# A change to a kernel

A Trainium2 kernel in raw Bass. Each change is traced through the code before it is run; then its result is given, and at the end why.

## The inputs

From the reference program:

~~~python
kernel_name = 'mk_audio_tower_d1_tok_audfeat256_r4_84e5c6'
~~~

The reference program's inputs, by name, type and shape:

~~~text
x: float32 [32, 256, 64]
L0_tok_w: float32 [64]
L0_tok_b: float32 [1]
L0_attn_Wq: float32 [64, 64]
L0_attn_bq: float32 [64]
L0_attn_Wk: float32 [64, 64]
L0_attn_bk: float32 [64]
L0_attn_Wv: float32 [64, 64]
L0_attn_bv: float32 [64]
L0_attn_Wo: float32 [64, 64]
L0_attn_bo: float32 [64]
L0_ffn_gamma: float32 [64]
L0_ffn_beta: float32 [64]
L0_ffn_Wr: float32 [64, 8]
L0_ffn_br: float32 [8]
L0_ffn_W1: float32 [8, 64, 128]
L0_ffn_b1: float32 [8, 128]
L0_ffn_W2: float32 [8, 128, 64]
L0_ffn_b2: float32 [8, 64]
~~~

## The kernel

This version passes the check below. Parts that the changes do not touch are left out, as marked.

~~~python
import concourse.bass as bass
from concourse import mybir
from concourse.alu_op_type import AluOpType as ALU
from contextlib import ExitStack
def audio_tower_kernel(
    nc: bass.Bass,
    x: bass.AP,
    tok_w: bass.AP,
    tok_b: bass.AP,
    Wq: bass.AP,
    bq: bass.AP,
    Wk: bass.AP,
    bk: bass.AP,
    Wv: bass.AP,
    bv: bass.AP,
    Wo: bass.AP,
    bo: bass.AP,
    gamma: bass.AP,
    beta: bass.AP,
    Wr: bass.AP,
    br: bass.AP,
    W1: bass.AP,
# ... lines 23 to 26 left out
):
    fp32 = mybir.dt.float32
    bf16 = mybir.dt.bfloat16
    ACT = mybir.ActivationFunctionType
    AX = mybir.AxisListType
    B, N, D = x.shape
    S = out.shape[1]
    P = 128
    T = N // P
    R = 2
    Q = S // R
    NE, HID = W1.shape[0], W1.shape[2]
    UB = 4
    UNITS = B // UB
    TU = UB * T
    C = 2 * S
    G = 4
    MB = 3
    VX = D + 2
    SCALE = float(D) ** -0.5
    EPS = 1e-5
    STAT = 6
    x_rows = x.rearrange("b (p t) d -> p b (t d)", t=T)
    out_rows = out.rearrange("b (p r) d -> p b (r d)", r=R)
    mixd = nc.dram_tensor("mixd", (UNITS, 2 * NE, C), fp32).ap()
    scored = nc.dram_tensor("scored", (UNITS, UB * N), fp32).ap()
    rdend = nc.dram_tensor("rdend", (UNITS, 2 * G, Q), fp32).ap()
    rstd2d = nc.dram_tensor("rstd2d", (UNITS, 2 * G, Q), fp32).ap()
    ctx = ExitStack()
    with ctx:
        def sb(name, shape, dt=fp32):
            return ctx.enter_context(nc.sbuf_tensor(name, shape, dt))
        def sem(name):
            return ctx.enter_context(nc.semaphore(name))
        ident = sb("ident", [P, P])
        block_mean = sb("block_mean", [P, P])
        center = sb("center", [P, P])
        ones2 = sb("ones2", [P, 32])
        one_col = sb("one_col", [P, 1])
        eps_col = sb("eps_col", [P, 1])
        tie = sb("tie", [P, 3, P])
        row_no = sb("row_no", [P, S])
        neg_half = sb("neg_half", [P, TU])
        falling = sb("falling", [Q, NE])
        tok_row = sb("tok_row", [1, D + 1])
        one_row = sb("one_row", [1, P])
        wb_bc = sb("wb_bc", [P, D + 1])
        w_bc, b_col = wb_bc[:, 0:D], wb_bc[:, D:D + 1]
        bo_col = sb("bo_col", [P, 1])
        wq_nat = sb("wq_nat", [D, 2, D])
        wk_nat = sb("wk_nat", [D, 2, D])
        wv_nat = sb("wv_nat", [D, 2, D])
        wo_nat = sb("wo_nat", [D, D])
        flat = sb("flat", [D, D])
        neg_mean = sb("neg_mean", [D, 3])
        w_cen = [sb(f"w_cen{i}", [D, 2, D]) for i in range(3)]
        woT = sb("woT", [D, D])
        bq_raw = sb("bq_raw", [P, 1])
        bq_col = sb("bq_col", [P, 1])
        bk_col = sb("bk_col", [P, 1])
        bv_col = sb("bv_col", [D, 1])
        wq_bd = sb("wq_bd", [P, P])
        wk_bd = sb("wk_bd", [P, P])
        wv_x = sb("wv_x", [P, VX])
        vbias = sb("vbias", [Q, VX])
        gamma_col = sb("gamma_col", [P, 1])
        beta_col = sb("beta_col", [D, 1])
        wr_raw = sb("wr_raw", [P, NE])
        wr_bd = sb("wr_bd", [P, 4, NE])
        lgw = sb("lgw", [P, Q])
        br_bc = sb("br_bc", [Q, NE])
        br_eff = sb("br_eff", [Q, 2, NE])
        w1_raw = sb("w1_raw", [P, NE, HID])
        w1_g = sb("w1_g", [P, NE, HID])
        b1_nat = sb("b1_nat", [NE, HID])
        b1_T = sb("b1_T", [HID, NE])
        b1_eff = sb("b1_eff", [HID, NE])
        w2_sb = sb("w2_sb", [HID, NE, D])
        b2_nat = sb("b2_nat", [NE, 2 * D])
        b2_col = sb("b2_col", [P, NE])
        X = sb("X", [P, B, T * D])
        xw = [sb(f"xw{i}", [P, TU, D]) for i in range(2)]
        score = [sb(f"score{i}", [P, TU]) for i in range(3)]
        scoreT = sb("scoreT", [TU, P])
        expneg = sb("expneg", [P, TU])
        one_plus = [sb(f"one_plus{i}", [P, TU]) for i in range(2)]
        stat = [sb(f"stat{i}", [P, TU, STAT]) for i in range(2)]
        apart = sb("apart", [P, TU])
        apart2 = sb("apart2", [P, TU])
        inner = sb("inner", [P, TU])
        plus2 = sb("plus2", [P, TU])
        eps_g = sb("eps_g", [P, TU])
        outer = sb("outer", [P, TU])
        inner16 = sb("inner16", [P, TU])
        spread4 = sb("spread4", [P, TU])
        inv = sb("inv", [P, TU])
        XZ = [sb(f"XZ{i}", [P, TU, D]) for i in range(2)]
        gate = [sb(f"gate{i}", [P, TU]) for i in range(2)]
        srow = [sb(f"srow{i}", [P, UB, N]) for i in range(2)]
        ahead = sb("ahead", [P, TU, N], bf16)
        pick = [sb(f"pick{i}", [P, TU, S]) for i in range(2)]
        H = sb("H", [P, UNITS, C])
        zT = [sb(f"zT{i}", [P, C]) for i in range(2)]
        qT = sb("qT", [P, 2, S])
        kT = sb("kT", [P, 2, S])
        v = [sb(f"v{i}", [Q, 2, 2, R, VX]) for i in range(2)]
        nmax = [sb(f"nmax{i}", [Q, 2 * R]) for i in range(2)]
        E = [sb(f"E{i}", [Q, 2, R, S]) for i in range(2)]
        den = [sb(f"den{i}", [Q, 2, 2, R]) for i in range(2)]
        rden_qk = sb("rden_qk", [Q, 2 * G])
        rdenT = sb("rdenT", [2 * G, Q])
        rdbc = sb("rdbc", [P, C])
        ET = [sb(f"ET{i}", [Q, 2, R * S]) for i in range(2)]
        OT = sb("OT", [P, C])
        attn = sb("attn", [P, C])
        sq2 = sb("sq2", [P, C])
        wide2 = sb("wide2", [P, Q])
        veps2 = sb("veps2", [Q, 2 * G])
        rstd2 = sb("rstd2", [Q, 2 * G])
        rstd2T = sb("rstd2T", [2 * G, Q])
        rbc2 = sb("rbc2", [P, C])
        uT = sb("uT", [P, UNITS, C])
        lg = sb("lg", [Q, 2 * G, NE])
        is1 = sb("is1", [Q, 2 * G, NE])
        pr1 = sb("pr1", [Q, 2 * G, NE])
        top2 = sb("top2", [Q, 2 * G])
        is2 = sb("is2", [Q, 2 * G, NE])
        pr2 = sb("pr2", [Q, 2 * G, NE])
        sel2 = sb("sel2", [Q, 2 * G, NE])
        gap = sb("gap", [Q, 2 * G])
        tanh = sb("tanh", [Q, 2 * G])
        lean = sb("lean", [Q, 2 * G, NE])
        mix = sb("mix", [Q, 2 * G, NE])
        mT = sb("mT", [2 * G * NE, Q])
        mb = [sb(f"mb{i}", [P, NE, C]) for i in range(MB)]
        hid = [sb(f"hid{i}", [HID, 2, C]) for i in range(4)]
        ye = [sb(f"ye{i}", [P, C]) for i in range(4)]
        acc = [sb(f"acc{i}", [P, C]) for i in range(4)]
        warm = sb("warm", [HID, 1])
        y = [sb(f"y{i}", [Q, 2, 2, R, D]) for i in range(4)]
        PD = [ctx.enter_context(nc.psum_tensor(f"PD{i}", [P, 2, 512], fp32)) for i in range(4)]
        z_ps = hT_ps = OT_ps = PD[0][:, 0, 0:C]
        tie_ps = PD[0][:, 1, 0:3 * P]
        rank_ps = [PD[0][:, 1, 3 * P + TU * i:3 * P + TU * (i + 1)] for i in range(2)]
        qk_ps, ET_ps = PD[1][:, :, 0:2 * S], PD[1][0:Q, :, 0:R * S]
        S_ps, v_ps = [PD[1 + i][0:Q, :, 0:R * S] for i in range(2)], PD[2][0:Q, :, 0:2 * R * VX]
        scoreT_ps = PD[2][0:TU, 0, 0:P]
        bank2 = [u % 2 if u < UNITS - 2 else 1 for u in range(UNITS)]
        c2_ps = [PD[3][:, b, 0:C] for b in bank2]
        var2_ps = [PD[3][0:Q, b, C:C + 2 * G] for b in bank2]
        wide2_ps = [PD[3][:, b, C:C + Q] for b in bank2]
        rstd2T_ps = [PD[3][0:2 * G, b, C:C + Q] for b in bank2]
        rdenT_ps = [PD[3][0:2 * G, (u + 1) % 2, C:C + Q] for u in range(UNITS - 1)] + [PD[0][0:2 * G, 0, C:C + Q]]
        hid_ps = [PD[2], PD[1]]
        y_ps = [PD[3][:, 0, 0:C], PD[0][:, 0, 0:C]]
        mT_ps = PD[0][0:2 * G * NE, 1, 0:Q]
        back_ps = PD[3][0:Q, 1, :]
        last_ps = [PD[3][0:Q, 1, 0:2 * P], PD[2][0:Q, 0, 0:2 * P]]
        line0_ps = PD[1][:, :, :]
        wb_ps = PD[2][:, 1, 0:D + 1]
        ssum = PD[0][:, 1, 504:504 + TU]
        def scratch(i):
            return PD[0][0:Q, 1, i * 64:(i + 1) * 64].rearrange("p (g e) -> p g e", e=NE)
        sel1_s, lg2_s, both_s, diff_s = (scratch(i) for i in range(1, 5))
        lg_ps = PD[0][0:Q, 1, 344:344 + P]
        lgw_ps = [PD[1 if n <= 1 else 2][:, 0, C:C + Q] for n in range(UNITS)]
        top1_s, pm1_s, pm2_s = (PD[0][0:Q, 1, 320 + 8 * i:328 + 8 * i] for i in range(3))
        fall_s, rden, rden_q = (PD[0][0:Q, 1, 480 + 8 * i:488 + 8 * i] for i in range(3))
        wqT_ps, wkT_ps, woT_ps = PD[3][:, 0, 0:D], PD[3][:, 0, D:2 * D], PD[3][0:D, 0, 2 * D:3 * D]
        wv_ps, bv_ps = PD[3][:, 1, 0:D], PD[3][0:Q, 1, D:2 * D]
        w1b_ps, b1_ps, b2_ps, wrb_ps = (PD[3][:, 1, 2 * D + NE * i:2 * D + NE * (i + 1)] for i in range(4))
        wrb_ps = wrb_ps[0:Q]
        x_in = [sem(f"x_in{i}") for i in range(UNITS)]
        tok_in, wbp_ok, wb_ok, w2_in = sem("tok_in"), sem("wbp_ok"), sem("wb_ok"), sem("w2_in")
        attn_in, ffn_in, w1_in, late_in = sem("attn_in"), sem("ffn_in"), sem("w1_in"), sem("late_in")
        w_in, bo_in, flat_ok, cen_ok = sem("w_in"), sem("bo_in"), sem("flat_ok"), sem("cen_ok")
        N_ATTN, N_FFN, N_W1, N_LATE = 8, 6, 2, 3
        pool_prep, pe_prep, act_prep, dve_prep = sem("pool_prep"), sem("pe_prep"), sem("act_prep"), sem("dve_prep")
        xw0_ok, line0_ok = sem("xw0_ok"), sem("line0_ok")
        xw_ok, sc_ok, scoreTp_ok, scoreT_ok, scored_ok = (
            sem("xw_ok"), sem("sc_ok"), sem("scoreTp_ok"), sem("scoreT_ok"), sem("scored_ok"))
        plus_ok = sem("plus_ok")
        expneg_ok, gate_ok, xg_ok, cmp_ok, pick_ok = sem("expneg_ok"), sem("gate_ok"), sem("xg_ok"), sem("cmp_ok"), sem("pick_ok")
        srow_in = [sem(f"srow_in{i}") for i in range(2)]
        hTp_ok, hT_ok = sem("hTp_ok"), sem("hT_ok")
        stat_ok, spread_ok, inv_ok, xz_ok, zp_ok, z_ok = (
            sem("stat_ok"), sem("spread_ok"), sem("inv_ok"), sem("xz_ok"), sem("zp_ok"), sem("z_ok"))
        xz0_ok = sem("xz0_ok")
        SPREAD = 8
        qkp_ok, vp_ok, q_ok, k_ok, v_ok = sem("qkp_ok"), sem("vp_ok"), sem("q_ok"), sem("k_ok"), sem("v_ok")
        S_ok, max_ok, exp_ok, ETp_ok, ET_ok, OTp_ok, OT_ok = (
            sem("S_ok"), sem("max_ok"), sem("exp_ok"), sem("ETp_ok"), sem("ET_ok"), sem("OTp_ok"), sem("OT_ok"))
        rd_step, rdenTp_ok, rdenT_ok, rdend_ok, rd_in, attn_ok, h1_ok = (
            sem("rd_step"), sem("rdenTp_ok"), sem("rdenT_ok"), sem("rdend_ok"), sem("rd_in"), sem("attn_ok"), sem("h1_ok"))
        wide2p_ok, wide2_ok = sem("wide2p_ok"), sem("wide2_ok")
        c2p_ok, sq2_ok, var2p_ok, veps2_ok, rstd2_ok = sem("c2p_ok"), sem("sq2_ok"), sem("var2p_ok"), sem("veps2_ok"), sem("rstd2_ok")
        rstd2Tp_ok, rstd2T_ok, rstd2d_ok, rb2_in, u_ok = (
            sem("rstd2Tp_ok"), sem("rstd2T_ok"), sem("rstd2d_ok"), sem("rb2_in"), sem("u_ok"))
        lgw_ok = sem("lgw_ok")
        lgp_ok, top, tanh_ok, mTp_ok, mT_ok, mixd_ok = (
            sem("lgp_ok"), sem("top"), sem("tanh_ok"), sem("mTp_ok"), sem("mT_ok"), sem("mixd_ok"))
        mb_in = [[sem(f"mb_in{i}_{h}") for h in range(2)] for i in range(MB)]
        TOP = 17
        hidp_ok, hid_ok, yp_ok, ye_ok, acc_ok = sem("hidp_ok"), sem("hid_ok"), sem("yp_ok"), sem("ye_ok"), sem("acc_ok")
        backp_ok, y_ok, ye63_ok = sem("backp_ok"), sem("y_ok"), sem("ye63_ok")
        stored = [sem(f"stored{i}") for i in range(4)]
        last_ok, last_y_ok = [sem(f"last_ok{i}") for i in range(2)], sem("last_y_ok")
        block = ctx.enter_context(nc.Block())
        K = UNITS * NE
        def unit(s, lag):
            return s - lag if 0 <= s - lag < UNITS else None
        def tile(u):
            return slice(u * UB, (u + 1) * UB)
        def cols(pr, qt=0, n=1):
            c0 = pr * S + qt * Q
            return slice(c0, c0 + n * Q)
        halves = [slice(p * D, (p + 1) * D) for p in range(2)]
        def load_x(queue, u):
            queue.dma_start(X[:, tile(u), :], x_rows[:, tile(u), :]).then_inc(x_in[u], 16)
        def load_x0(queue, half):
            bs = slice(half * UB // 2, (half + 1) * UB // 2)
            queue.dma_start(X[:, bs, :], x_rows[:, bs, :]).then_inc(x_in[0], 16)
        def read_mix(queue, n, half):
            queue.wait_ge(mixd_ok, 16 * (n + 1))
            if n >= MB:
                queue.wait_ge(ye_ok, NE * (n - MB + 1))
            e0, e1 = half * NE // 2, (half + 1) * NE // 2
            for i, p in enumerate(halves):
                queue.dma_start(mb[n % MB][p, e0:e1, :].rearrange("p e c -> p (e c)"),
                                mixd[n, i * NE + e0:i * NE + e1, :].rearrange("e c -> (e c)").partition_broadcast(D))\
                    .then_inc(mb_in[n % MB][half], 16)
        def store_last(queue, done, pr):
            queue.wait_ge(done, UNITS if pr == 0 else 1)
            b0 = (UNITS - 1) * UB + 2 * pr
            queue.dma_start(out_rows[:, b0:b0 + 2, :],
                            y[3][:, pr, :, :, :].rearrange("q p r d -> q p (r d)")).then_inc(stored[3], 16)
        @block.sync
        def _(sp):
            sp.dma_start(tok_row[:, 0:D], tok_w.unsqueeze(0)).then_inc(tok_in, 16)
            load_x0(sp, 0)
            load_x(sp, 1)
            sp.dma_start(wo_nat[:, :], Wo).then_inc(attn_in, 16)
            for p in halves:
                sp.dma_start(bq_raw[p, :], bq.unsqueeze(1)).then_inc(attn_in, 16)
                sp.dma_start(bk_col[p, :], bk.unsqueeze(1)).then_inc(attn_in, 16)
            sp.dma_start(bv_col[:, :], bv.unsqueeze(1)).then_inc(attn_in, 16)
            sp.dma_start(vbias[:, D:D + 1], bq[0:1].partition_broadcast(Q)).then_inc(attn_in, 16)
            sp.dma_start(vbias[:, D + 1:VX], bk[0:1].partition_broadcast(Q)).then_inc(attn_in, 16)
            def write_scores(u):
                sp.wait_ge(scoreT_ok, u)
                sp.dma_start(scored[u].rearrange("(g p) -> g p", p=P), scoreT[:, :]).then_inc(scored_ok, 16)
            def read_scores(u):
                sp.wait_ge(scored_ok, 16 * u)
                if u >= 3:
                    sp.wait_ge(cmp_ok, TU * (u - 1))
                sp.dma_start(srow[u % 2][:, :, :].rearrange("p b n -> p (b n)"), scored[u].partition_broadcast(P))\
                    .then_inc(srow_in[u % 2], 16)
            def spread(dst, line, done):
                for i, p in enumerate(halves):
                    sp.dma_start(dst[p, :], line[i * G:(i + 1) * G, :].rearrange("g q -> (g q)").partition_broadcast(D))\
                        .then_inc(done, 16)
            def write_den(u):
                sp.wait_ge(rdenT_ok, u + 1)
                sp.dma_start(rdend[u], rdenT[:, :]).then_inc(rdend_ok, 16)
            def read_den(u):
                sp.wait_ge(rdend_ok, 16 * (u + 1))
                if u >= 1:
                    sp.wait_ge(attn_ok, u)
                spread(rdbc, rdend[u], rd_in)
            def write_std2(u):
                sp.wait_ge(rstd2T_ok, u + 1)
                sp.dma_start(rstd2d[u], rstd2T[:, :]).then_inc(rstd2d_ok, 16)
            def read_std2(u):
                sp.wait_ge(rstd2d_ok, 16 * (u + 1))
                if u >= 1:
                    sp.wait_ge(u_ok, u)
                spread(rbc2, rstd2d[u], rb2_in)
            def write_mix(n):
                sp.wait_ge(mT_ok, n + 1)
                sp.dma_start(mixd[n].rearrange("r (g q) -> g r q", g=G), mT[:, :]).then_inc(mixd_ok, 16)
            def store(n):
                sp.wait_ge(y_ok, n + 1)
                sp.dma_start(out_rows[:, tile(n), :],
                             y[n % 4][:, :, :, :, :].rearrange("q a p r d -> q (a p) (r d)")).then_inc(stored[n % 4], 16)
# ... lines 311 to 369 left out
        def _(pool):
            pool.wait_ge(dve_prep, 1)
            pool.affine_select(out=tie[:, 0, :], in_=tie[:, 0, :], compare_op=ALU.is_gt, fill=0.0, base=1,
                               pattern=[[-1, P]], channel_multiplier=1).then_inc(pool_prep, 1)
            pool.affine_select(out=tie[:, 1:3, :], in_=tie[:, 1:3, :], compare_op=ALU.is_gt, fill=0.0, base=0,
                               pattern=[[0, 2], [-1, P]], channel_multiplier=1).then_inc(pool_prep, 1)
            pool.iota(row_no[:, :], pattern=[[1, R], [R, Q]], base=0, channel_multiplier=0,
                      allow_small_or_imprecise_dtypes=True).then_inc(pool_prep, 1)
            pool.affine_select(out=ident[:, :], in_=ident[:, :], compare_op=ALU.not_equal, fill=1.0,
                               base=0, pattern=[[-1, P]], channel_multiplier=1).then_inc(pool_prep, 1)
            pool.iota(falling[:, :], pattern=[[-1, NE]], base=NE, channel_multiplier=0,
                      allow_small_or_imprecise_dtypes=True).then_inc(pool_prep, 1)
            pool.wait_ge(wb_ok, 1)
            def weigh(u):
                pool.wait_ge(x_in[u], 16)
                if u >= 2:
                    pool.wait_ge(sc_ok, 2 * (u - 2) + 1)
                pool.tensor_tensor(xw[u % 2][:, :, :], X[:, tile(u), :].rearrange("p b (t d) -> p (b t) d", d=D),
                                   w_bc[:, None, :].to_broadcast([P, TU, D]), ALU.mult).then_inc(xw_ok, 1)
            def apply_gate(u):
                pool.wait_ge(gate_ok, u + 1)
                pool.wait_ge(xz_ok, u + 1)
                if u >= 1:
                    pool.wait_ge(xw_ok, u)
                x_u = X[:, tile(u), :].rearrange("p b (t d) -> p (b t) d", d=D)
                pool.tensor_tensor(x_u, x_u, gate[u % 2][:, :, None].to_broadcast([P, TU, D]), ALU.mult).then_inc(xg_ok, 1)
# ... lines 396 to 427 left out
            def inverse_std2(u):
                pool.wait_ge(veps2_ok, u + 1)
                if u >= 1:
                    pool.wait_ge(rstd2Tp_ok, u)
                pool.tensor_tensor(rstd2[:, :], veps2[:, :], neg_half[0:Q, :], ALU.pow).then_inc(rstd2_ok, 1)
            def scale_out(u):
                pool.wait_ge(OT_ok, u + 1)
                pool.wait_ge(rd_in, 32 * (u + 1))
                if u >= 1:
                    pool.wait_ge(h1_ok, u)
                pool.tensor_tensor(attn[:, :], OT[:, :], rdbc[:, :], ALU.mult).then_inc(attn_ok, 1)
            def residual(u):
                pool.wait_ge(attn_ok, u + 1)
                pool.wait_ge(hT_ok, u + 1)
                pool.tensor_tensor(H[:, u, :], H[:, u, :], attn[:, :], ALU.add).then_inc(h1_ok, 1)
# ... lines 443 to 496 left out
            def centre_weights():
                act.wait_ge(w_in, 48)
                for i, w in enumerate((wq_nat, wk_nat, wv_nat)):
                    if i >= 1:
                        act.wait_ge(flat_ok, i)
                    act.activation(flat[:, :], w[:, 0, :], ACT.Copy, scale=-1.0 / D,
                                   accum_out=neg_mean[:, i:i + 1]).then_inc(flat_ok, 1)
                for i, w in enumerate((wq_nat, wk_nat, wv_nat)):
                    act.wait_ge(flat_ok, i + 1)
                    act.activation(w_cen[i][:, :, :], w[:, :, :], ACT.Identity, bias=neg_mean[:, i:i + 1]).then_inc(cen_ok, 1)
            def prepare_attn():
                act.wait_ge(pe_prep, 1)
                act.wait_ge(dve_prep, 2)
                act.activation(woT[:, :], woT_ps, ACT.Copy).then_inc(act_prep, 1)
                for p in halves:
                    act.activation(wq_bd[p, p], wqT_ps[p, :], ACT.Copy)
                    act.activation(wk_bd[p, p], wkT_ps[p, :], ACT.Copy)
                act.activation(wv_x[:, D:D + 1], wqT_ps[:, 0:1], ACT.Copy)
                act.activation(wv_x[:, D + 1:VX], wkT_ps[:, 0:1], ACT.Copy)
                act.wait_ge(pe_prep, 2)
                act.activation(wv_x[:, 0:D], wv_ps, ACT.Copy)
                act.activation(vbias[:, 0:D], bv_ps, ACT.Copy).then_inc(act_prep, 1)
                act.activation(bq_col[:, :], bq_raw[:, :], ACT.Copy, scale=SCALE).then_inc(act_prep, 1)
            def prepare_ffn():
                act.wait_ge(w1_in, 16 * N_W1)
                act.wait_ge(late_in, 16 * N_LATE)
                act.activation(w1_g[:, :, :], w1_raw[:, :, :], ACT.Identity, scale=gamma_col[:, 0:1]).then_inc(act_prep, 1)
            def exp_neg(u):
                act.wait_ge(sc_ok, 2 * u + 2)
                if u >= 1:
                    act.wait_ge(plus_ok, u)
                act.activation(expneg[:, :], score[u % 3][:, :], ACT.Exp, scale=-1.0).then_inc(expneg_ok, 1)
            def one_plus_exp(u):
                act.wait_ge(expneg_ok, u + 1)
                if u == 0:
                    act.wait_ge(dve_prep, 2)
                if u >= 2:
                    act.wait_ge(spread_ok, SPREAD * (u - 1))
                    act.wait_ge(gate_ok, u - 1)
                act.activation(one_plus[u % 2][:, :], expneg[:, :], ACT.Identity, bias=one_col[:, 0:1]).then_inc(plus_ok, 1)
            def copy_scoreT(u):
                act.wait_ge(scoreTp_ok, u)
                if u >= 2:
                    act.wait_ge(scored_ok, 16 * (u - 1))
                act.activation(scoreT[:, :], scoreT_ps, ACT.Copy).then_inc(scoreT_ok, 1)
            def copy_denT(u):
                act.wait_ge(rdenTp_ok, u + 1)
                if u >= 1:
                    act.wait_ge(rdend_ok, 16 * u)
                act.activation(rdenT[:, :], rdenT_ps[u], ACT.Copy).then_inc(rdenT_ok, 1)
            def copy_std2T(u):
                act.wait_ge(rstd2Tp_ok, u + 1)
                if u >= 1:
                    act.wait_ge(rstd2d_ok, 16 * u)
                act.activation(rstd2T[:, :], rstd2T_ps[u], ACT.Copy).then_inc(rstd2T_ok, 1)
            def copy_hT(u):
                act.wait_ge(hTp_ok, u + 1)
                if u == 0:
                    act.wait_ge(bo_in, 32)
                act.activation(H[:, u, :], hT_ps, ACT.Identity, bias=bo_col[:, 0:1]).then_inc(hT_ok, 1)
            def copy_z(u):
                act.wait_ge(zp_ok, u + 1)
                if u >= 2:
                    act.wait_ge(vp_ok, u - 1)
                act.activation(zT[u % 2][:, :], z_ps, ACT.Copy, scale=2.0).then_inc(z_ok, 1)
            def copy_q(u):
                act.wait_ge(qkp_ok, u + 1)
                if u >= 1:
                    act.wait_ge(S_ok, 2 * u)
                act.activation(qT[:, :, :], qk_ps[:, :, 0:S], ACT.Identity, bias=bq_col[:, 0:1], scale=SCALE).then_inc(q_ok, 1)
            def copy_k(u):
                act.activation(kT[:, :, :], qk_ps[:, :, S:2 * S], ACT.Identity, bias=bk_col[:, 0:1]).then_inc(k_ok, 1)
# ... lines 569 to 581 left out
            def copy_ET(u, pr):
                act.wait_ge(ETp_ok, 2 * u + pr + 1)
                if u >= 1:
                    act.wait_ge(OTp_ok, 2 * (u - 1) + pr + 1)
                act.activation(ET[pr][:, :, :], ET_ps, ACT.Copy).then_inc(ET_ok, 1)
            def copy_OT(u):
                act.wait_ge(OTp_ok, 2 * (u + 1))
                if u == UNITS - 1:
                    act.wait_ge(rdenTp_ok, u + 1)
                if u >= 1:
                    act.wait_ge(attn_ok, u)
                act.activation(OT[:, :], OT_ps, ACT.Copy).then_inc(OT_ok, 1)
            def squares2(u):
                act.wait_ge(c2p_ok, u + 1)
                if u >= 1:
                    act.wait_ge(wide2p_ok, min(u, UNITS - 2))
                if u == UNITS - 1:
                    act.wait_ge(var2p_ok, u)
                act.activation(sq2[:, :], c2_ps[u], ACT.Square, scale=((1.0 + EPS) / D) ** 0.5).then_inc(sq2_ok, 1)
            def copy_wide2(u):
                act.wait_ge(wide2p_ok, u + 1)
                if u >= 1:
                    act.wait_ge(var2p_ok, u)
                act.activation(wide2[:, :], wide2_ps[u], ACT.Identity, bias=eps_col[:, 0:1]).then_inc(wide2_ok, 1)
            def copy_var2(u):
                act.wait_ge(var2p_ok, u + 1)
                if u >= 1:
                    act.wait_ge(rstd2_ok, u)
                act.activation(veps2[:, :], var2_ps[u], ACT.Copy).then_inc(veps2_ok, 1)
            def gap_tanh(n):
                act.wait_ge(top, TOP * n + 13)
                act.activation(tanh[:, :], gap[:, :], ACT.Tanh, scale=0.5).then_inc(tanh_ok, 1)
            def copy_mT(n):
                act.wait_ge(mTp_ok, n + 1)
                if n >= 1:
                    act.wait_ge(mixd_ok, 16 * n)
                act.activation(mT[:, :], mT_ps, ACT.Copy, scale=0.5).then_inc(mT_ok, 1)
            def copy_logits(n):
                if n >= 1:
                    act.wait_ge(lgp_ok, n)
                act.activation(lgw[:, :], lgw_ps[n], ACT.Copy).then_inc(lgw_ok, 1)
            def gelu(k):
                e = k % NE
                act.wait_ge(hidp_ok, k + 1)
                if e == NE // 2 and k // NE + 2 < UNITS:
                    copy_logits(k // NE + 2)
                if k >= 4:
                    act.wait_ge(yp_ok, k - 3)
                act.activation(hid[k % 4][:, :, :], hid_ps[k % 2][:, :, 0:C], ACT.Gelu,
                               bias=b1_eff[:, e:e + 1]).then_inc(hid_ok, 1)
            def copy_y(n):
                act.wait_ge(backp_ok, n + 1)
                if n >= 4:
                    act.wait_ge(stored[n % 4], 16 * (n // 4))
                for pr in range(2):
                    last = act.activation(y[n % 4][:, pr, :, :, :].rearrange("q p r d -> q r p d"),
                                          back_ps.rearrange("q (a r p d) -> q a r p d", a=2, r=R, p=2)[:, pr],
                                          ACT.Copy)
                last.then_inc(y_ok, 1)
            def copy_last_y():
                act.wait_ge(backp_ok, UNITS)
                act.wait_ge(stored[3], 16 * (UNITS // 4 - 1))
                act.activation(y[3][:, 0, :, :, :].rearrange("q p r d -> q r p d"),
                               last_ps[0].rearrange("q (r p d) -> q r p d", r=R, p=2), ACT.Copy).then_inc(y_ok, 1)
            exp_neg(0)
            one_plus_exp(0)
            centre_weights()
            copy_scoreT(1)
            exp_neg(1)
            one_plus_exp(1)
            prepare_attn()
            load_x(act, 3)
            for s in range(UNITS):
                if (u := unit(s, 1)) is not None:
                    copy_ET(u, 0)
                copy_z(s)
                if (u := unit(s, -2)) is not None:
                    copy_scoreT(u)
                if (u := unit(s, 3)) is not None:
                    copy_std2T(u)
                if (u := unit(s, 1)) is not None:
                    copy_ET(u, 1)
                if s >= 1:
                    copy_hT(s)
                if (u := unit(s, -2)) is not None:
                    exp_neg(u)
                if (u := unit(s, -4)) is not None:
                    load_x(act, u)
                if (u := unit(s, 1)) is not None:
                    copy_denT(u)
                if (u := unit(s, -2)) is not None:
                    one_plus_exp(u)
                if s == UNITS - 1:
                    gap_tanh(0)
                copy_q(s)
                copy_k(s)
                if s >= UNITS - 2:
                    copy_logits(s - (UNITS - 2))
                if (u := unit(s, 2)) is not None:
                    squares2(u)
                    copy_wide2(u)
                if s == UNITS - 1:
                    copy_mT(0)
                if (u := unit(s, 2)) is not None:
                    copy_var2(u)
                softmax(s, 0)
                if s < UNITS - 1:
                    softmax(s, 1, [0])
                    if s == 0:
                        copy_hT(s)
                    else:
                        copy_OT(s - 1)
                    softmax(s, 1, [1])
                else:
                    softmax(s, 1)
                    copy_OT(s - 1)
                if s == 1:
                    prepare_ffn()
            act.wait_ge(dve_prep, 7)
            act.activation(warm[:, :], b1_eff[:, 0:1], ACT.Gelu)
            copy_ET(UNITS - 1, 1)
            for k in range(K):
                gelu(k)
                if k == 1:
                    copy_std2T(UNITS - 3)
                    gap_tanh(1)
                    copy_denT(UNITS - 1)
                    copy_OT(UNITS - 1)
                if k == 3:
                    copy_mT(1)
                if k in (5, 7):
                    read_mix(act, 1, (k - 5) // 2)
                if k == 7:
                    squares2(UNITS - 2)
                if k == 21:
                    squares2(UNITS - 1)
                if k >= 11 and k % NE == 3 and k // NE + 1 < UNITS:
                    gap_tanh(k // NE + 1)
                if k >= 13 and k % NE == 5 and k // NE + 1 < UNITS:
                    copy_mT(k // NE + 1)
                if k == 13:
                    copy_std2T(UNITS - 2)
                if k == 27:
                    copy_std2T(UNITS - 1)
                if k >= 15 and k % NE == 7 and k // NE + 1 < UNITS:
                    read_mix(act, k // NE + 1, 0)
                if k >= 17 and k % NE == 1 and k // NE < UNITS:
                    read_mix(act, k // NE, 1)
                if k in (35, 37, 39, 41):
                    copy_y((k - 35) // 2)
                if k >= 40 and k % NE == 3:
                    copy_y(k // NE - 1)
            copy_last_y()
            store_last(act, y_ok, 0)
        @block.tensor
        def _(pe):
            def prepare_attn():
                pe.wait_ge(attn_in, 16 * N_ATTN)
                pe.wait_ge(cen_ok, 3)
                pe.transpose(wqT_ps, w_cen[0][:, :, :].rearrange("o c d -> o (c d)"), ident[0:D, 0:D])
                pe.transpose(wkT_ps, w_cen[1][:, :, :].rearrange("o c d -> o (c d)"), ident[0:D, 0:D])
                pe.transpose(woT_ps, wo_nat[:, :], ident[0:D, 0:D]).then_inc(pe_prep, 1)
                pe.wait_ge(act_prep, 1)
                pe.matmul(wv_ps, w_cen[2][:, :, :].rearrange("o c d -> o (c d)"), woT[:, :], start=True, stop=True)
                pe.matmul(bv_ps, bv_col[:, 0:1].to_broadcast([D, Q]), woT[:, :], start=True, stop=True)\
                    .then_inc(pe_prep, 1)
            def expert_bias(e0, e1):
                pe.wait_ge(rdenT_ok, 1)
                pe.wait_ge(ffn_in, 16 * N_FFN)
                pe.wait_ge(w1_in, 16 * N_W1)
                for e in range(e0, e1):
                    pe.matmul(w1b_ps[:, e:e + 1], w1_raw[0:D, e, :], beta_col[:, :], start=True, stop=True)
            def prepare_ffn():
                pe.matmul(wrb_ps, beta_col[:, 0:1].to_broadcast([D, Q]), wr_raw[0:D, :], start=True, stop=True)
                pe.transpose(b1_ps, b1_nat[:, :], ident[0:NE, 0:NE])
                pe.transpose(b2_ps, b2_nat[:, :], ident[0:NE, 0:NE]).then_inc(pe_prep, 1)
            def spread_score0():
                pe.wait_ge(sc_ok, 2)
                for g in range(TU):
                    last = pe.transpose(line0_ps[:, g // 4, (g % 4) * P:(g % 4 + 1) * P],
                                        score[0][:, g:g + 1].to_broadcast([P, P]), ident[:, :])
                    if g % 4 == 3:
                        last.then_inc(line0_ok, 1)
            def turn_score(u):
                pe.wait_ge(sc_ok, 2 * u + 2)
                if u >= 2:
                    pe.wait_ge(scoreT_ok, u - 1)
                if u >= 3:
                    pe.wait_ge(exp_ok, 2 * (u - 2))
                pe.transpose(scoreT_ps, score[u % 3][:, :], ident[:, :]).then_inc(scoreTp_ok, 1)
            def select_z(u, pr):
                pe.wait_ge(pick_ok, 2 * u + pr + 1)
                if u == 0 and pr == 0:
                    pe.wait_ge(xz0_ok, 1)
                else:
                    pe.wait_ge(xz_ok, u + 1)
                if u == 1:
                    pe.wait_ge(hT_ok, u)
                if u >= 2:
                    pe.wait_ge(OT_ok, u - 1)
                for t in range(T):
                    for p in range(2):
                        g = (2 * pr + p) * T + t
                        last = pe.matmul(z_ps[halves[p], cols(pr, 0, R)], XZ[u % 2][:, g, :], pick[u % 2][:, g, :],
                                         start=(t == 0), stop=(t == T - 1))
                if pr == 1:
                    last.then_inc(zp_ok, 1)
            def select(u, pr):
                pe.wait_ge(xg_ok, u + 1)
                pe.wait_ge(z_ok, u + 1)
                for t in range(T):
                    for p in range(2):
                        b = 2 * pr + p
                        last = pe.matmul(hT_ps[halves[p], cols(pr, 0, R)], X[:, u * UB + b, t * D:(t + 1) * D],
                                         pick[u % 2][:, b * T + t, :], start=(t == 0), stop=(t == T - 1))
                if pr == 1:
                    last.then_inc(hTp_ok, 1)
            def turn_den(u):
                pe.wait_ge(rd_step, 3 * (u + 1))
                if 3 <= u < UNITS - 1:
                    pe.wait_ge(u_ok, u - 2)
                pe.transpose(rdenT_ps[u], rden_qk[:, :], ident[0:Q, 0:Q]).then_inc(rdenTp_ok, 1)
            def turn_std2(u):
                pe.wait_ge(rstd2_ok, u + 1)
                pe.transpose(rstd2T_ps[u], rstd2[:, :], ident[0:Q, 0:Q]).then_inc(rstd2Tp_ok, 1)
            def project(u):
                pe.wait_ge(z_ok, u + 1)
                if u == 0:
                    pe.wait_ge(act_prep, 3)
                else:
                    pe.wait_ge(ET_ok, 2 * u)
                if u >= UNITS - 2:
                    logits(u - (UNITS - 2))
                for i, w in enumerate((wq_bd, wk_bd)):
                    for pr in range(2):
                        for p in range(2):
                            last = pe.matmul(qk_ps[halves[p ^ pr], pr, i * S:(i + 1) * S], w[halves[p], halves[p]],
                                             zT[u % 2][halves[p], cols(pr, 0, R)], start=True, stop=True)
                last.then_inc(qkp_ok, 1)
            def values(u):
                pe.wait_ge(scoreT_ok, min(u + 2, UNITS - 1))
                if u >= 1:
                    pe.wait_ge(exp_ok, 2 * u)
                for i in range(2 * R):
                    for p in range(2):
                        last = pe.matmul(v_ps[:, p, i * VX:(i + 1) * VX], zT[u % 2][halves[p], i * Q:(i + 1) * Q],
                                         wv_x[halves[p], :], start=True, stop=True)
                last.then_inc(vp_ok, 1)
            def scores(u, pr):
                pe.wait_ge(q_ok, u + 1)
                pe.wait_ge(k_ok, u + 1)
                if pr == 0 and u >= UNITS - 2:
                    pe.wait_ge(lgw_ok, u - (UNITS - 2) + 1)
                if pr == 1:
                    pe.wait_ge(v_ok, 2 * (u + 1))
                for qt in range(R):
                    for p in range(2):
                        last = pe.matmul(S_ps[pr][:, p, qt * S:(qt + 1) * S], qT[halves[p ^ pr], pr, qt * Q:(qt + 1) * Q],
                                         kT[halves[p ^ pr], pr, :], start=True, stop=True)
                last.then_inc(S_ok, 1)
            def turn_exp(u, pr):
                pe.wait_ge(exp_ok, 2 * u + pr + 1)
                pe.wait_ge(k_ok, u + 1)
                if pr == 1:
                    pe.wait_ge(ET_ok, 2 * u + 1)
                for p in range(2):
                    for kt in range(R):
                        for qt in range(R):
                            last = pe.transpose(ET_ps[:, p, kt * S + qt * Q:kt * S + (qt + 1) * Q],
                                                E[pr][:, p, qt, kt * Q:(kt + 1) * Q], ident[0:Q, 0:Q])
                last.then_inc(ETp_ok, 1)
            def attend(u, pr):
                pe.wait_ge(ET_ok, 2 * u + pr + 1)
                pe.wait_ge(v_ok, 2 * (u + 1))
                if pr == 0:
                    pe.wait_ge(hT_ok, min(u + 2, UNITS))
                    if u == UNITS - 1:
                        pe.wait_ge(OT_ok, u)
                for kt in range(R):
                    for p in range(2):
                        last = pe.matmul(OT_ps[halves[p], cols(pr, 0, R)], v[u % 2][:, p, pr, kt, 0:D],
                                         ET[pr][:, p, kt * S:(kt + 1) * S], start=(kt == 0), stop=(kt == R - 1))
                last.then_inc(OTp_ok, 1)
            def centre2(u):
                pe.wait_ge(h1_ok, u + 1)
                if u <= 1:
                    pe.wait_ge(dve_prep, 7)
                else:
                    pe.wait_ge(u_ok, u - 1 if u < UNITS - 2 else u)
                if u + 1 < UNITS - 1:
                    pe.wait_ge(rdenT_ok, u + 2)
                pe.matmul(c2_ps[u], center[:, :], H[:, u, :], start=True, stop=True).then_inc(c2p_ok, 1)
            def variance2_wide(u):
                pe.wait_ge(sq2_ok, u + 1)
                for g in range(G):
                    last = pe.matmul(wide2_ps[u][32 * g:32 * (g + 1), :], ones2[:, :], sq2[:, g * Q:(g + 1) * Q],
                                     start=True, stop=True)
                last.then_inc(wide2p_ok, 1)
            def variance2_rows(u):
                pe.wait_ge(wide2_ok, u + 1)
                pe.matmul(var2_ps[u], wide2[:, :], ident[:, :].rearrange("k (g x) -> k x g", x=32)[:, 0:2, :],
                          start=True, stop=True).then_inc(var2p_ok, 1)
            def variance2(u):
                pe.wait_ge(sq2_ok, u + 1)
                for g in range(G):
                    last = pe.matmul(var2_ps[u].rearrange("q (p g) -> q p g", g=G)[:, :, g], sq2[:, g * Q:(g + 1) * Q],
                                     ones2[:, 0:2], start=True, stop=True)
                last.then_inc(var2p_ok, 1)
            def logits(n):
                pe.wait_ge(u_ok, n + 1)
                for g in range(G):
                    pe.matmul(lgw_ps[n][32 * g:32 * (g + 1), :], wr_bd[:, :, :].rearrange("p a e -> p (a e)"),
                              uT[:, n, g * Q:(g + 1) * Q], start=True, stop=True)
            def turn_logits(n):
                pe.wait_ge(lgw_ok, n + 1)
                if n == 0:
                    pe.wait_ge(dve_prep, 8)
                else:
                    pe.wait_ge(mT_ok, n)
                pe.transpose(lg_ps, lgw[:, :], ident[:, :]).then_inc(lgp_ok, 1)
            def turn_mix(n):
                pe.wait_ge(top, TOP * (n + 1))
                pe.transpose(mT_ps, mix[:, :, :].rearrange("q g e -> q (g e)"), ident[0:Q, 0:Q]).then_inc(mTp_ok, 1)
            def hidden(k):
                n, e = divmod(k, NE)
                if k == 0:
                    pe.wait_ge(act_prep, 4)
                    pe.wait_ge(w2_in, 16)
                    pe.wait_ge(exp_ok, 2 * UNITS)
                if k == 1:
                    pe.wait_ge(ET_ok, 2 * UNITS)
                if k >= 2:
                    pe.wait_ge(hid_ok, k - 1)
                if k % NE == 0:
                    pe.wait_ge(u_ok, n + 1)
                if e == NE // 2 and n + 2 < UNITS:
                    logits(n + 2)
                for p in range(2):
                    last = pe.matmul(hid_ps[k % 2][:, p, 0:C], w1_g[halves[p], e, :], uT[halves[p], n, :],
                                     start=True, stop=True)
                last.then_inc(hidp_ok, 1)
            def second(k):
                e = k % NE
                pe.wait_ge(hid_ok, k + 1)
                if k == 0:
                    pe.wait_ge(u_ok, UNITS - 3)
                if k == 1:
                    pe.wait_ge(OT_ok, UNITS)
                    pe.wait_ge(rdenT_ok, UNITS)
                if k >= 2:
                    pe.wait_ge(ye_ok, k - 1)
                for p in range(2):
                    last = pe.matmul(y_ps[k % 2][halves[p], :], w2_sb[:, e, :], hid[k % 4][:, p, :], start=True, stop=True)
                last.then_inc(yp_ok, 1)
            def turn_back(n):
                pe.wait_ge(acc_ok, NE * (n + 1))
                if n == 0:
                    pe.wait_ge(u_ok, UNITS)
                else:
                    pe.wait_ge(y_ok, n)
                for g in range(G):
                    last = pe.transpose(back_ps[:, g * P:(g + 1) * P], acc[n % 4][:, g * Q:(g + 1) * Q], ident[:, :])
                last.then_inc(backp_ok, 1)
            pe.wait_ge(tok_in, 32)
            pe.wait_ge(dve_prep, 1)
            pe.matmul(wb_ps, one_row[:, :], tok_row[:, :], start=True, stop=True).then_inc(wbp_ok, 1)
            pe.wait_ge(pool_prep, 4)
            spread_score0()
            turn_score(1)
            prepare_attn()
            for s in range(UNITS):
                if s == UNITS - 1:
                    turn_logits(0)
                select_z(s, 0)
                select_z(s, 1)
                if (u := unit(s, -2)) is not None:
                    turn_score(u)
                if (u := unit(s, 3)) is not None:
                    turn_std2(u)
                if (u := unit(s, 1)) is not None:
                    turn_exp(u, 1)
                if s >= 1:
                    select(s, 0)
                    select(s, 1)
                if (u := unit(s, 1)) is not None:
                    turn_den(u)
                project(s)
                if (u := unit(s, 2)) is not None:
                    centre2(u)
                if s == UNITS - 1:
                    turn_mix(0)
                values(s)
                if (u := unit(s, 2)) is not None:
                    variance2_wide(u)
                if s == 1:
                    expert_bias(0, 2)
                scores(s, 0)
                if (u := unit(s, 2)) is not None:
                    variance2_rows(u)
                if s == 1:
                    expert_bias(2, 4)
                scores(s, 1)
                if s == 0:
                    select(s, 0)
                    select(s, 1)
                if s == 1:
                    expert_bias(4, 6)
                if (u := unit(s, 1)) is not None:
                    attend(u, 0)
                    attend(u, 1)
                if s == 1:
                    expert_bias(6, NE)
                    prepare_ffn()
                if s == UNITS - 1:
                    turn_logits(1)
                turn_exp(s, 0)
            hidden(0)
            turn_exp(UNITS - 1, 1)
            attend(UNITS - 1, 0)
            hidden(1)
            attend(UNITS - 1, 1)
            turn_den(UNITS - 1)
            turn_std2(UNITS - 3)
            for k in range(2, K, 2):
                hidden(k)
                hidden(k + 1)
                second(k - 2)
                second(k - 1)
                if k == 2:
                    turn_mix(1)
                if k == 6:
                    centre2(UNITS - 2)
                if k == 8:
                    variance2(UNITS - 2)
                if k == 12:
                    turn_std2(UNITS - 2)
                if k == 20:
                    centre2(UNITS - 1)
                if k == 22:
                    variance2(UNITS - 1)
                if k == 26:
                    turn_std2(UNITS - 1)
                if k in (34, 36, 38, 40):
                    turn_back((k - 34) // 2)
                if k >= 40 and k % NE == 2:
                    turn_back(k // NE - 1)
                if k % NE == 6 and k // NE + 2 < UNITS:
                    turn_logits(k // NE + 2)
                if k >= 12 and k % NE == 4 and k // NE + 1 < UNITS:
                    turn_mix(k // NE + 1)
            second(K - 2)
            second(K - 1)
            pe.wait_ge(y_ok, UNITS - 1)
            for pr in range(2):
                pe.wait_ge(last_ok[pr], 4)
                for r in range(R):
                    last = pe.transpose(last_ps[pr][:, r * P:(r + 1) * P], acc[3][:, cols(pr, r)], ident[:, :])
                last.then_inc(backp_ok, 1)
        @block.vector
        def _(dve):
            dve.memset(one_row[:, :], 1.0)
            dve.memset(tie[:, :, :], -2e-38)
            dve.memset(ident[:, :], 0.0).then_inc(dve_prep, 1)
            dve.memset(block_mean[:, :], 0.0)
            dve.memset(ones2[:, :], 0.0)
            dve.memset(one_col[:, :], 1.0)
            dve.memset(eps_col[:, :], EPS * EPS)
            dve.memset(wq_bd[:, :], 0.0)
            dve.memset(wk_bd[:, :], 0.0)
            dve.memset(wr_bd[:, :, :], 0.0)
            dve.memset(neg_half[:, :], -0.5).then_inc(dve_prep, 1)
            def weigh0():
                dve.wait_ge(x_in[0], 32)
                dve.wait_ge(wb_ok, 1)
                dve.tensor_tensor(xw[0][:, :, :], X[:, tile(0), :].rearrange("p b (t d) -> p (b t) d", d=D),
                                  w_bc[:, None, :].to_broadcast([P, TU, D]), ALU.mult).then_inc(xw0_ok, 1)
            def score_sum(u):
                if u == 0:
                    dve.wait_ge(xw0_ok, 1)
                else:
                    dve.wait_ge(xw_ok, u)
                    dve.wait_ge(sc_ok, 2 * u)
                dve.tensor_reduce(ssum, xw[u % 2][:, :, :], AX.X, ALU.add).then_inc(sc_ok, 1)
                dve.wait_ge(sc_ok, 2 * u + 1)
                if u >= 3:
                    if u >= 4:
                        dve.wait_ge(scoreTp_ok, u - 3)
                    dve.wait_ge(expneg_ok, u - 2)
                    dve.wait_ge(cmp_ok, TU * (u - 2))
                dve.tensor_tensor(score[u % 3][:, :], ssum, b_col.to_broadcast([P, TU]), ALU.add).then_inc(sc_ok, 1)
            def gate_value(u):
                dve.wait_ge(plus_ok, u + 1)
                if u >= 2:
                    dve.wait_ge(xg_ok, u - 1)
                dve.reciprocal(gate[u % 2][:, :], one_plus[u % 2][:, :]).then_inc(gate_ok, 1)
            tie_sb = tie[:, :, :].rearrange("p a b -> p (a b)")
            def compare(u, pr):
                if u == 0:
                    dve.wait_ge(line0_ok, pr + 1)
                else:
# ... lines 1082 to 1091 left out
            def one_hot(u, prs=(0, 1)):
                dve.wait_ge(cmp_ok, TU * u + 4 * (prs[-1] + 1))
                if u >= 2:
                    dve.wait_ge(hTp_ok, u - 1)
                gs, n = slice(4 * prs[0], 4 * (prs[-1] + 1)), 4 * len(prs)
                dve.tensor_tensor(pick[u % 2][:, gs, :], row_no[:, None, :].to_broadcast([P, n, S]),
                                  rank_ps[u % 2][:, gs, None].to_broadcast([P, n, S]), ALU.is_equal)\
                    .then_inc(pick_ok, len(prs))
            def statistics(u):
                dve.wait_ge(x_in[u], 32 if u == 0 else 16)
                if u >= 2:
                    dve.wait_ge(spread_ok, SPREAD * (u - 1))
                for g in range(TU):
                    b, t = divmod(g, T)
                    last = dve.bn_stats(stat[u % 2][:, g, :], X[:, u * UB + b, t * D:(t + 1) * D])
                last.then_inc(stat_ok, 1)
            def copy_v(u):
                dve.wait_ge(vp_ok, u + 1)
                if u >= 2:
                    dve.wait_ge(OTp_ok, 2 * (u - 1))
                    dve.wait_ge(rd_step, 3 * (u - 1))
                for p in range(2):
                    dve.tensor_tensor(v[u % 2][:, p, :, :, :].rearrange("q a r c -> q (a r) c"),
                                      v_ps[:, p, :].rearrange("q (g c) -> q g c", c=VX),
                                      vbias[:, None, :].to_broadcast([Q, 2 * R, VX]), ALU.add).then_inc(v_ok, 1)
            def row_max(u, pr):
                dve.wait_ge(S_ok, 2 * u + pr + 1)
                if u >= 1:
                    dve.wait_ge(exp_ok, 2 * (u - 1) + pr + 1)
                for p in range(2):
                    dve.tensor_reduce(nmax[pr][:, p * R:(p + 1) * R], S_ps[pr][:, p, :].rearrange("q (r s) -> q r s", r=R),
                                      AX.X, ALU.max, negate=True).then_inc(max_ok, 1)
            def one_over_den(u):
                vu = v[u % 2][:, :, :, :, :].rearrange("q p a r c -> q p (a r) c")
# ... lines 1126 to 1137 left out
            def var_eps2(u):
                dve.wait_ge(var2p_ok, u + 1)
                if u >= 1:
                    dve.wait_ge(rstd2_ok, u)
                dve.tensor_scalar(veps2[:, :], var2_ps[u], EPS * EPS, None, ALU.add).then_inc(veps2_ok, 1)
            def normalise2(u):
                dve.wait_ge(rb2_in, 32 * (u + 1))
                dve.tensor_tensor(uT[:, u, :], c2_ps[u], rbc2[:, :], ALU.mult).then_inc(u_ok, 1)
            def prepare_router():
                dve.wait_ge(ffn_in, 16 * N_FFN)
                dve.wait_ge(late_in, 16 * N_LATE)
                for i, p in enumerate(halves):
                    dve.tensor_scalar(wr_bd[p, i, :], wr_raw[p, :], gamma_col[p, 0:1], None, ALU.mult)
            def prepare_ffn():
                dve.wait_ge(pe_prep, 3)
                dve.wait_ge(late_in, 16 * N_LATE)
                dve.tensor_copy(b1_T[:, :], b1_ps).then_inc(dve_prep, 1)
                dve.tensor_copy(b2_col[:, :], b2_ps)
                dve.wait_ge(dve_prep, 6)
                dve.tensor_tensor(br_eff[:, :, :], wrb_ps[:, None, :].to_broadcast([Q, 2, NE]),
                                  br_bc[:, None, :].to_broadcast([Q, 2, NE]), ALU.add)
                dve.tensor_tensor(b1_eff[:, :], w1b_ps, b1_T[:, :], ALU.add).then_inc(dve_prep, 1)
            def copy_ET0(u):
                dve.wait_ge(ETp_ok, 2 * u + 1)
                dve.wait_ge(OTp_ok, 2 * (u - 1) + 1)
                dve.tensor_copy(ET[0][:, :, :], ET_ps).then_inc(ET_ok, 1)
            def bc(a):
                return a[:, :, None].to_broadcast([Q, 2 * G, NE])
# ... lines 1166 to 1231 left out
            dve.wait_ge(dve_prep, 4)
            dve.tensor_tensor(center[:, :], ident[:, :], block_mean[:, :], ALU.subtract).then_inc(dve_prep, 1)
            dve.wait_ge(wbp_ok, 1)
            dve.tensor_copy(wb_bc[:, :], wb_ps).then_inc(wb_ok, 1)
# ... lines 1236 to 1317 left out
_INS = ['x', 'L0_tok_w', 'L0_tok_b', 'L0_attn_Wq', 'L0_attn_bq', 'L0_attn_Wk', 'L0_attn_bk', 'L0_attn_Wv',
        'L0_attn_bv', 'L0_attn_Wo', 'L0_attn_bo', 'L0_ffn_gamma', 'L0_ffn_beta', 'L0_ffn_Wr', 'L0_ffn_br',
        'L0_ffn_W1', 'L0_ffn_b1', 'L0_ffn_W2', 'L0_ffn_b2']
KEPT = 0.8
def kernel(**inputs):
# ... lines 1323 to 1328 left out
    for name in _INS:
        a = _np.ascontiguousarray(inputs[name])
        arrays[f"in_{name}"] = a
        args.append(nc.dram_tensor(f"in_{name}", a.shape, _mybir.dt.from_np(a.dtype), kind="ExternalInput").ap())
    b, n, d = inputs['x'].shape
    args.append(nc.dram_tensor("out_0", (b, max(1, int(n * KEPT)), d), _mybir.dt.float32, kind="ExternalOutput").ap())
# ... lines 1335 to 1338 left out
~~~

## The check

Each version is built for the chip and then run in the instruction-level simulator with its race detector on. The run must end, and the outputs must be finite and agree with the reference within bounds. A version can fail by a data race, a semaphore race, a deadlock, NaN or inf, wrong values, a read of memory that it has not written, or a refusal by the build. The simulator fills memory that was never written with NaN and refuses most reads of bytes that still belong to an earlier tile.

## Change 1, to the kernel above

~~~diff
--- before.py
+++ after.py
@@ -167,6 +167,7 @@
         PD = [ctx.enter_context(nc.psum_tensor(f"PD{i}", [P, 2, 512], fp32)) for i in range(4)]
         z_ps = hT_ps = OT_ps = PD[0][:, 0, 0:C]
         tie_ps = PD[0][:, 1, 0:3 * P]
+        fill_ps = PD[0][:, 0, C:C + Q]
         rank_ps = [PD[0][:, 1, 3 * P + TU * i:3 * P + TU * (i + 1)] for i in range(2)]
         qk_ps, ET_ps = PD[1][:, :, 0:2 * S], PD[1][0:Q, :, 0:R * S]
         S_ps, v_ps = [PD[1 + i][0:Q, :, 0:R * S] for i in range(2)], PD[2][0:Q, :, 0:2 * R * VX]
@@ -762,6 +763,9 @@
                                         score[0][:, g:g + 1].to_broadcast([P, P]), ident[:, :])
                     if g % 4 == 3:
                         last.then_inc(line0_ok, 1)
+            def fill(n):
+                for _ in range(n):
+                    pe.matmul(fill_ps, ident[:, :], ident[:, 0:Q], start=True, stop=True)
             def turn_score(u):
                 pe.wait_ge(sc_ok, 2 * u + 2)
                 if u >= 2:
@@ -948,11 +952,15 @@
             pe.wait_ge(pool_prep, 4)
             spread_score0()
             turn_score(1)
+            fill(1)
             prepare_attn()
+            fill(2)
             for s in range(UNITS):
                 if s == UNITS - 1:
                     turn_logits(0)
                 select_z(s, 0)
+                if s == 0:
+                    fill(1)
                 select_z(s, 1)
                 if (u := unit(s, -2)) is not None:
                     turn_score(u)
~~~

### Trace

**1. The diff, hunk by hunk.**
- `fill_ps = PD[0][:, 0, C:C + Q]` names a new view of bank 0 of `PD[0]`, all 128 partitions, next to `z_ps`.
- `fill(n)` issues n TensorE matmuls with `ident[:, :]` stationary, `ident[:, 0:Q]` moving, `start=True, stop=True`, and no wait or increment.
- `fill(1)` follows `turn_score(1)`, `fill(2)` follows `prepare_attn()`, and `fill(1)` sits between `select_z(0, 0)` and `select_z(0, 1)`.

**2. Shapes and bounds.** P is 128. The input name says 256 tokens features loosely, so the numbers are checked another way: `tie_ps` is 384 columns, the two `rank_ps` views take TU each, and `ssum` starts at 504 in a 512-column bank, so TU is at most 8. With N = 256, T = 2, TU = 8, `KEPT = 0.8` gives S = 204, Q = 102, C = 408. The view is columns 408 to 510 of 512, inside one bank. The passing code forms the same range in the last `rdenT_ps`, `PD[0][0:2 * G, 0, C:C + Q]`.

**3. Legality of the matmul.** Output [128, 102] fp32 in PSUM; K = 128, M = 128, 102 moving columns, both operands fp32 in SBUF starting at partition 0. The output is under one bank. `C` and `Q` are defined above the view, and `fill` is a local function of the tensor block, defined before its calls. Nothing here is refusable.

**4. Is `ident` complete before the first fill?** VectorE memsets it, then GpSimd's fourth increment of `pool_prep` is on `pool.affine_select(out=ident...)`. The tensor queue executes `pe.wait_ge(pool_prep, 4)` before `spread_score0()`, hence before every fill. The fourth increment comes from the fourth Pool instruction that signals, and no printed line writes `ident` afterwards. Each fill reads written data.

**5. Does a fill break an open accumulation?** The Trainium skill's PSUM page says that a first matmul clears has-written bits over the whole 2 KiB bank in the quadrants written. A fill writes four quadrants, so it clears every bit of the bank. That would ruin a group still open in `z_ps`. Run `select_z(0, 0)` with T = 2: t=0 p=0 start into partitions 0–63, columns 0–203; t=0 p=1 start into partitions 64–127; t=1 p=0 stop; t=1 p=1 stop. Both groups have ended when the loop exits, and the fill comes after the call. TensorE matmuls start and complete in program order, so all four sums are final. Then `select_z(0, 1)` starts fresh groups in columns 204–407 with `start=(t == 0)`. Clearing bits leaves data, so columns 0–203 keep their sums for `copy_z(0)`. The placement one line inside the loop would have been the harmful one.

**6. Can another engine be in bank 0 during a fill?** Printed users of that bank are `z_ps`, `hT_ps`, `OT_ps`, the last `rdenT_ps`, and `y_ps[1]`. The earliest reader is `copy_z(0)`, which holds at `act.wait_ge(zp_ok, 1)`; that increment rides on the last matmul of `select_z(0, 1)`, issued after all four fills. `copy_hT(0)` and `copy_OT(0)` come later still. VectorE's early PSUM traffic, `ssum`, `tie_ps` and `rank_ps`, is in `PD[0][:, 1, ...]`, the other bank. `line0_ps` is `PD[1]`, `wb_ps` is `PD[2]`, and the preparation outputs are `PD[3]`. Parts of compare, normalise, weighted, softmax and the vector main loop are left out; no printed view gives them an early access to bank 0.

**7. Fill against fill, and against the later owner of the columns.** The fills overwrite one another on one in-order engine, and nobody reads them. `turn_den(UNITS - 1)` later transposes onto partitions 0–7 of the same columns; it overwrites, and `copy_denT` waits on `rdenTp_ok` from that transpose. Stale identity values cannot reach an output.

**8. Semaphores and progress.** No increment or wait is added, so every count stands: `zp_ok` still rises once per unit. The fills have no wait to block on, so the tensor queue only runs longer. After `turn_score(1)` its `scoreTp_ok` increment is already attached to the transpose, not moved onto a fill.

**9. Weighing.** The riskiest new access is the fill between the two `select_z(0, ...)` calls, since it clears the bank's bits beside finished sums. It is closed by `stop=(t == T - 1)` having ended both groups, and the read side by `act.wait_ge(zp_ok, u + 1)`. No fault is found; these look like matmuls to keep the array clock warm, and the version should pass.

Verdict before the run: it passes the check (chance of passing: 94 in 100).

### Result

The version passed the check. It also gave the right result on a Trainium2 chip.

## Why change 1 passed

A near version failed with a data race:

~~~text
PsumBankConflict: PSUM bank conflict (core 0): PE WRITE(PD3) and the earlier Activation READ(PD3) both use PSUM bank 6, partitions 0-31, and nothing orders them: the earlier instruction is Activation instruction #23 and engine PE is only synchronized with Activation instructions through #18.
Prior Instruction I-788 : ACT Activation out=[dt.float32@wv_x_set+64:[[66, 128], [1, 1]]] in=[dt.float32@PD3_set:[[1024, 128], [1, 1]], 0, 1, 0] func=ActivationFunctionType.Copy 
[cut]
~~~

From that version to this one:

~~~diff
--- before.py
+++ after.py
@@ -168,5 +168,5 @@
         z_ps = hT_ps = OT_ps = PD[0][:, 0, 0:C]
         tie_ps = PD[0][:, 1, 0:3 * P]
-        fill_ps = PD[3][:, 0, 3 * P:4 * P]
+        fill_ps = PD[0][:, 0, C:C + Q]
         rank_ps = [PD[0][:, 1, 3 * P + TU * i:3 * P + TU * (i + 1)] for i in range(2)]
         qk_ps, ET_ps = PD[1][:, :, 0:2 * S], PD[1][0:Q, :, 0:R * S]
@@ -766,5 +766,5 @@
             def fill(n):
                 for _ in range(n):
-                    pe.matmul(fill_ps, ident[:, :], ident[:, :], start=True, stop=True)
+                    pe.matmul(fill_ps, ident[:, :], ident[:, 0:Q], start=True, stop=True)
             def turn_score(u):
                 pe.wait_ge(sc_ok, 2 * u + 2)
~~~

The place most easily broken is PSUM ownership: `fill` waits for nothing and signals nothing, so its bank must be one that no other engine uses before those matmuls finish, unless that use is already ordered against them. `fill_ps = PD[0][:, 0, C:C + Q]` gives it such a bank. The first printed reader there, `copy_z(0)`, waits on `zp_ok`, which rises on the last matmul of `select_z(0, 1)`, behind all four fills. TensorE matmuls complete in program order, by the skill's PSUM page.

The near version put `fill_ps` in `PD[3][:, 0, 3 * P:4 * P]`, bank 6 (3 × 2 + 0), which also holds `wqT_ps` and `wkT_ps`. The Activation named writes `wv_x` at +64 and reads `PD3` at its start: `act.activation(wv_x[:, D:D + 1], wqT_ps[:, 0:1], ACT.Copy)`. TensorE had waited only for `act_prep` 1, on the `woT` copy. That is Activation #18: four `wq_bd`/`wk_bd` copies follow, then #23. The message as printed does not show the PE instruction; since only the fill lines differ between the two versions it is a fill, likely one of the `fill(2)` after `prepare_attn()`.

Columns 384–511 and column 0 are disjoint, yet the pair conflicts. The deciding rule, from the PSUM page and the message, is bank × quadrant, not address. The changed moving width merely fits the new view.

The trace in hindsight. The forecast was right, by the true reason. Step 6 decided it: bank 0 of `PD[0]` has no printed early access by another engine, and `copy_z(0)` waits on `zp_ok`. Step 5 rightly closed the has-written risk, with one miscount: "all four sums are final" should be two sums, p=0 and p=1, each made of two matmuls. Recounted and sound: TU 8, S 204, Q 102, C 408, columns 408 to 509, four fills, partitions 0–7.

Step 6 rested partly on left-out parts of compare, normalise, weighted, softmax and the vector main loop. The passed check settles that doubt for the simulator, and the separate chip run gave right values. A fill inside the accumulation loop was not run.

To carry over. When adding unsynchronised filler matmuls, list every other engine's access to the target PSUM bank and quadrants up to that point, since spare columns in a bank still being read do not make it free; check too that no accumulation group is open there.
